# A longer early block table built from one batch less, and the last batch's routing pieces moved later and into the vector engine's expert steps

A Trainium2 kernel in raw Bass, reviewed for correctness before it was run.

## The reference

~~~python
import numpy as np
import jax
import jax.numpy as jnp
def _softmax(x, axis=-1):
    return jax.nn.softmax(x, axis=axis)
def _gelu(x):
    return jax.nn.gelu(x, approximate=True)
def _silu(x):
    return jax.nn.silu(x)
def _sigmoid(x):
    return jax.nn.sigmoid(x)
def _layernorm(x, axis=-1, eps=1e-05):
    m = jnp.mean(x, axis=axis, keepdims=True)
    v = jnp.var(x, axis=axis, keepdims=True)
    return (x - m) / jnp.sqrt(v + eps)
def _scatter_add(tgt, idx, src, axis=0):
    return tgt.at[idx].add(src)
def _segment_sum(src, seg, n):
    return jax.ops.segment_sum(src, seg, n)
kernel_name = 'mk_adaln_d1_jaxref_r8_59bf88'
def setup_inputs(seed: int=0):
    np.random.seed(seed)
    _w = jnp.asarray
    def _L0_attn_setup():
        import math
        import jax, jax.numpy as jnp
        import numpy as np
        HEAD_DIM = 128
        NUM_HEADS = 16
        ROPE_BASE = 10000.0
        def _rope_tables(seq_len, dim, dtype):
            inv_freq = 1.0 / ROPE_BASE ** (jnp.arange(0, dim, 2, dtype=jnp.float32) / dim)
            t = jnp.arange(seq_len, dtype=jnp.float32)
            freqs = jnp.einsum('i,j->ij', t, inv_freq)
            emb = jnp.concatenate([freqs, freqs], axis=-1)
            return (jnp.cos(emb).astype(dtype), jnp.sin(emb).astype(dtype))
        def _rotate_half(x):
            x1, x2 = jnp.split(x, 2, axis=-1)
            return jnp.concatenate([-x2, x1], axis=-1)
        def _apply_rope(x, cos, sin):
            return x * cos[None, :, None, :] + _rotate_half(x) * sin[None, :, None, :]
        key = jax.random.key(seed)
        k1, k2, k3 = jax.random.split(key, 3)
        B, S, dim = (2, 256, 256)
        out_dim = (NUM_HEADS + 2 * NUM_HEADS) * HEAD_DIM
        x = jax.random.normal(k1, (B, S, dim), dtype=jnp.float32)
        w_qkv = jax.random.normal(k2, (out_dim, dim), dtype=jnp.float32) * 0.02
        w_out = jax.random.normal(k3, (dim, NUM_HEADS * HEAD_DIM), dtype=jnp.float32) * 0.02
        return {'x': x, 'w_qkv': w_qkv, 'w_out': w_out}
    _L0_attn_in = _L0_attn_setup()
    def _L0_ffn_setup():
        import jax, jax.numpy as jnp
        import numpy as np
        JITTER_EPS = 0.01
        NUM_EXPERTS = 8
        TOP_K = 2
        HIDDEN = 256
        INTER = 512
        def _routing(logits):
            top2_vals, top2_idx = jax.lax.top_k(logits, TOP_K)
            def one_multiplier(thresh, base_scores, sel):
                factor = jnp.maximum(jnp.abs(logits), thresh)
                jitter_mask = (thresh - logits) / factor > 2.0 * JITTER_EPS
                s = jnp.where(jitter_mask, -jnp.inf, base_scores)
                p = jax.nn.softmax(s, axis=-1)
                return jnp.take_along_axis(p, sel[:, None], axis=-1)
            m1 = one_multiplier(top2_vals[:, 0:1], logits, top2_idx[:, 0])
            sel0_onehot = jax.nn.one_hot(top2_idx[:, 0], logits.shape[-1], dtype=bool)
            scores2 = jnp.where(sel0_onehot, -jnp.inf, logits)
            m2 = one_multiplier(top2_vals[:, 1:2], scores2, top2_idx[:, 1])
            multiplier = jnp.concatenate([m1, m2], axis=-1)
            return (multiplier, top2_idx)
        key = jax.random.key(seed)
        ks = jax.random.split(key, 5)
        B, S = (2, 256)
        hidden_states = jax.random.normal(ks[0], (B, S, HIDDEN), dtype=jnp.float32)
        scale_h = 1.0 / np.sqrt(HIDDEN)
        scale_i = 1.0 / np.sqrt(INTER)
        gate_w = jax.random.normal(ks[1], (NUM_EXPERTS, HIDDEN), dtype=jnp.float32) * scale_h
        w1 = jax.random.normal(ks[2], (NUM_EXPERTS, INTER, HIDDEN), dtype=jnp.float32) * scale_h
        w3 = jax.random.normal(ks[3], (NUM_EXPERTS, INTER, HIDDEN), dtype=jnp.float32) * scale_h
        w2 = jax.random.normal(ks[4], (NUM_EXPERTS, HIDDEN, INTER), dtype=jnp.float32) * scale_i
        return {'hidden_states': hidden_states, 'gate_w': gate_w, 'w1': w1, 'w2': w2, 'w3': w3}
    _L0_ffn_in = _L0_ffn_setup()
    _L0_c = _w((lambda *s: np.random.randn(*s).astype(np.float32) * 0.05)(8, 256))
    _L0_wmod = _w((lambda *s: np.random.randn(*s).astype(np.float32) * 0.05)(256, 6 * 256) * 256 ** (-0.5))
    _d = {'L0_attn_x': _L0_attn_in['x'], 'L0_attn_w_qkv': _L0_attn_in['w_qkv'], 'L0_attn_w_out': _L0_attn_in['w_out'], 'L0_ffn_gate_w': _L0_ffn_in['gate_w'], 'L0_ffn_w1': _L0_ffn_in['w1'], 'L0_ffn_w2': _L0_ffn_in['w2'], 'L0_ffn_w3': _L0_ffn_in['w3'], 'L0_c': _L0_c, 'L0_wmod': _L0_wmod}
    _x0 = _d['L0_attn_x']
    _d['L0_attn_x'] = jax.random.normal(jax.random.fold_in(jax.random.key(seed), 1), (8, 256, 256), dtype=_x0.dtype)
    del _x0
    return _d
def reference(L0_attn_x, L0_attn_w_qkv, L0_attn_w_out, L0_ffn_gate_w, L0_ffn_w1, L0_ffn_w2, L0_ffn_w3, L0_c, L0_wmod):
    def _L0_attn_ref(x, w_qkv, w_out):
        import math
        import jax, jax.numpy as jnp
        import numpy as np
        HEAD_DIM = 128
        NUM_HEADS = 16
        ROPE_BASE = 10000.0
        def _rope_tables(seq_len, dim, dtype):
            inv_freq = 1.0 / ROPE_BASE ** (jnp.arange(0, dim, 2, dtype=jnp.float32) / dim)
            t = jnp.arange(seq_len, dtype=jnp.float32)
            freqs = jnp.einsum('i,j->ij', t, inv_freq)
            emb = jnp.concatenate([freqs, freqs], axis=-1)
            return (jnp.cos(emb).astype(dtype), jnp.sin(emb).astype(dtype))
        def _rotate_half(x):
            x1, x2 = jnp.split(x, 2, axis=-1)
            return jnp.concatenate([-x2, x1], axis=-1)
        def _apply_rope(x, cos, sin):
            return x * cos[None, :, None, :] + _rotate_half(x) * sin[None, :, None, :]
        B, S, _ = x.shape
        H, D = (NUM_HEADS, HEAD_DIM)
        qkv = jnp.einsum('bsd,od->bso', x, w_qkv)
        qkv = qkv.reshape(B, S, 3 * H, D)
        q = qkv[:, :, :H, :]
        k = qkv[:, :, H:2 * H, :]
        v = qkv[:, :, 2 * H:, :]
        cos, sin = _rope_tables(S, D, x.dtype)
        q = _apply_rope(q, cos, sin)
        k = _apply_rope(k, cos, sin)
        scale = 1.0 / math.sqrt(D)
        logits = jnp.einsum('bqhd,bkhd->bhqk', q, k) * scale
        attn = jax.nn.softmax(logits.astype(jnp.float32), axis=-1).astype(logits.dtype)
        out = jnp.einsum('bhqk,bkhd->bqhd', attn, v)
        out = out.reshape(B, S, H * D)
        return jnp.einsum('bso,do->bsd', out, w_out)
    def _L0_ffn_ref(hidden_states, gate_w, w1, w2, w3):
        import jax, jax.numpy as jnp
        import numpy as np
        JITTER_EPS = 0.01
        NUM_EXPERTS = 8
        TOP_K = 2
        HIDDEN = 256
        INTER = 512
        def _routing(logits):
            top2_vals, top2_idx = jax.lax.top_k(logits, TOP_K)
            def one_multiplier(thresh, base_scores, sel):
                factor = jnp.maximum(jnp.abs(logits), thresh)
                jitter_mask = (thresh - logits) / factor > 2.0 * JITTER_EPS
                s = jnp.where(jitter_mask, -jnp.inf, base_scores)
                p = jax.nn.softmax(s, axis=-1)
                return jnp.take_along_axis(p, sel[:, None], axis=-1)
            m1 = one_multiplier(top2_vals[:, 0:1], logits, top2_idx[:, 0])
            sel0_onehot = jax.nn.one_hot(top2_idx[:, 0], logits.shape[-1], dtype=bool)
            scores2 = jnp.where(sel0_onehot, -jnp.inf, logits)
            m2 = one_multiplier(top2_vals[:, 1:2], scores2, top2_idx[:, 1])
            multiplier = jnp.concatenate([m1, m2], axis=-1)
            return (multiplier, top2_idx)
        B, S, H = hidden_states.shape
        x = hidden_states.reshape(-1, H)
        logits = jnp.einsum('th,eh->te', x, gate_w)
        multiplier, top2_idx = _routing(logits)
        out = jnp.zeros_like(x)
        for e in range(NUM_EXPERTS):
            w_e = jnp.sum(multiplier * (top2_idx == e), axis=-1)
            h = jax.nn.silu(x @ w1[e].T) * (x @ w3[e].T)
            out = out + w_e[:, None] * (h @ w2[e].T)
        return out.reshape(B, S, H)
    x = L0_attn_x
    mod = (_silu(L0_c) @ L0_wmod).reshape(L0_c.shape[0], 6, 1, -1)
    sa, ca, ga, sb, cb, gb = (mod[:, 0], mod[:, 1], mod[:, 2], mod[:, 3], mod[:, 4], mod[:, 5])
    ga = (2 * (ga >= 0) - 1) * jnp.maximum(jnp.abs(ga), 0.25)
    gb = (2 * (gb >= 0) - 1) * jnp.maximum(jnp.abs(gb), 0.25)
    h = _layernorm(x, axis=-1) * (1 + ca) + sa
    x = x + ga * _L0_attn_ref(h, L0_attn_w_qkv, L0_attn_w_out)
    h = _layernorm(x, axis=-1) * (1 + cb) + sb
    x = x + gb * _L0_ffn_ref(h, L0_ffn_gate_w, L0_ffn_w1, L0_ffn_w2, L0_ffn_w3)
    return x
_drawn_inputs = setup_inputs
def setup_inputs(seed=0):
    import zlib
    import numpy as np
    out = dict(_drawn_inputs(seed))
    spreads = {}
    factors = {'L0_attn_w_qkv': 4.686, 'L0_attn_w_out': 4.424}
    for name, (base, spread) in spreads.items():
        noise = np.random.default_rng([zlib.crc32(name.encode()), seed]).standard_normal(out[name].shape)
        drawn = base * np.exp(spread * noise) if base else spread * noise
        out[name] = jnp.asarray(drawn.astype(out[name].dtype))
    for name, factor in factors.items():
        out[name] = (out[name] * factor).astype(out[name].dtype)
    return out
~~~

## The kernel before

This version passed the check below.

Parts that the change does not touch are left out, as marked.

~~~python
from contextlib import ExitStack
import concourse.bass as bass
from concourse import mybir
F32 = mybir.dt.float32
F16 = mybir.dt.float16
I32 = mybir.dt.int32
ALU = mybir.AluOpType
ACT = mybir.ActivationFunctionType
AX = mybir.AxisListType
P = 128
B, S, D = 8, 256, 256
H, DH = 16, 128
E, F = 8, 512
T = B * S
NT = T // P
TT = S // P
KT = D // P
NMOD = 6
EPS = 1e-5
GATE_FLOOR = 0.25
W_UP = 64.0
V_UP = 16.0
P_UP = 256.0
O_UP = 16.0
PASSES = ((0, 0), (0, 1), (1, 0))
HQ = 4
NG = H // HQ
FT = F // P
FW = 2 * KT * F + FT * D
FPART = FW // NG
NB = 2 * T // P + E - 1
EARLY = 10
assert ((B - 1) * S * 2 - E * (P - 1)) // P >= EARLY
XS = T + P
XW = D + 2
G_UP = 16.0
FAR = 3.0e38
JITTER = 0.02
M16_AT, EXP_AT, ROUTE_OPS, TABLE_OPS = 13, 14, 26, 23
TABLE_AT = {"count": 0, "experts": 14, "first rows": 17}
CHAIN = {"first": 0, "second": 7, "both": 12, "kept": 15, "weights": 17, "rows": 22}
LATE = ["gate", "add", "statistics", "moments", "normalise", "shift", "transpose", "logits",
        "first", "second", "both", "kept", "weights", "rows", "scatter 0", "scatter 1"]
PREP = ["normalise", "transpose", "modulate", "low half"]
BETWEEN = {-2: ["gate", "add", "statistics", "moments"], -1: ["normalise"], 0: ["shift", "transpose"],
           1: ["logits", "first"], 2: ["second", "both"], 3: ["kept", "weights"],
           4: ["rows", "scatter 0"], 5: ["scatter 1", "count", "tails 0"],
           6: ["experts", "first rows", "tails 1"]}
assert [p for k in BETWEEN for p in BETWEEN[k] if p in LATE] == LATE
TABLE_STAGES = ("count", "experts", "first rows")
TABLE = 24 + E * NT + 2 * NB * E + NT + NB
YR = 2 * (T + 1)
WCOLS = H * 3 * KT * DH
WALL = WCOLS + H * D
NCH = 16
CH = WALL // NCH
ORDER = (0, 1, 2, 3, 12, 4, 5, 6, 7, 13, 8, 9, 10, 14, 11, 15)
STAGES = 3
assert len(ORDER) == NCH and WALL - WCOLS == 4 * CH and WCOLS == 12 * CH
def chunks_before(i):
    if i == -HQ:
        return range(1, STAGES)
    n = STAGES + (i + HQ - 1)
    return range(n, n + 1) if n < NCH else ()
def chunks_for(i):
    heads = min(i + 5, H)
    used = set(range(-(-heads * 3 * KT * DH // CH)))
    if i > 0:
        used |= {12 + n for n in range((i - 1) // (CH // D) + 1)}
    return 1 + max(ORDER.index(n) for n in used)
def build(nc, x, c, wmod, rope, wall, gate_w, fw, table, out, mscr, wscr, xrows, yrows):
    with ExitStack() as ctx:
        def sb(name, shape, dt=F32):
            return ctx.enter_context(nc.sbuf_tensor(name, shape, dt))
        def bank(name):
            return ctx.enter_context(nc.psum_tensor(name, [P, 512], F32))
        def sem(name):
            return ctx.enter_context(nc.semaphore(name))
        arena = sb("arena", [P, E * 2 * FW], F16)
        spans = (2 * WCOLS, 2 * B * KT * S, 2 * H * D, 2 * H * S)
        assert sum(spans) == E * 2 * FW
        cuts = [sum(spans[:i]) for i in range(5)]
        qkv16 = arena[:, cuts[0]:cuts[1]].rearrange("p (a n) -> p a n", a=2)
        hT = arena[:, cuts[1]:cuts[2]].rearrange("p (a b k s) -> p a b k s", a=2, b=B, k=KT)
# ... lines 85 to 88 left out
        xs = sb("xs", [P, NT, D])
        stage = sb("stage", [P, 1 + STAGES, CH])
        split16 = sb("split16", [P, 2, FPART], F16)
        rope_sb = sb("rope_sb", [P, 2, TT * 2 * DH])
# ... lines 93 to 204 left out
        tails, tails_zero, tails_zero_too, coding, coded, code_out, held_done = (
            sem(n) for n in ("tails", "tails_zero", "tails_zero_too", "coding", "coded", "code_out", "held_done"))
        yg_in = [sem(f"yg_in{i}") for i in range(B)]
        gb_in, stored = sem("gb_in"), sem("stored")
        fin_first, fin_both, fin_gated, fin_done = (
            sem(n) for n in ("fin_first", "fin_both", "fin_gated", "fin_done"))
        block = ctx.enter_context(nc.Block())
        def batch_steps(n, step, late, prep, first=None):
            for g in range(NG):
                for j in range(HQ):
                    if first:
                        first(g * HQ + j)
                    step(n * H + (g * HQ + j), j, n, g * HQ + j, g)
                    if late:
                        late(n - 1, LATE[g * HQ + j])
                    if prep and g * HQ + j < len(PREP):
                        prep(n + 1, PREP[g * HQ + j])
        def run_heads(step, late, prep, first, eng):
            for piece in PREP:
                prep(0, piece)
            for i in range(-HQ, 0):
                first(i)
                step(i, i % HQ, 0, i, 0)
            batch_steps(0, step, None, prep, first)
            with eng.Fori(1, B - 1) as n:
                batch_steps(n, step, late, prep)
            batch_steps(B - 1, step, late, None)
            late(B - 1, "project")
        def head_out(half, h):
            return oT[:, half, h, :]
        def weights_chunk(half, n):
            if n * CH < WCOLS:
                return qkv16[:, half, n * CH:(n + 1) * CH]
            first = (n * CH - WCOLS) // D
            return wo16[:, half, first:first + CH // D, :].rearrange("p h n -> p (h n)")
        def exists(i, ahead):
            return not isinstance(i, int) or 0 <= i + ahead < B * H
        def at(i, b, h, ahead):
            if isinstance(i, int):
                return divmod(i + ahead, H)
            if h + ahead < H:
                return b, h + ahead
            return b + 1, h + ahead - H
        def wait(eng, s, value):
            if not (isinstance(value, int) and value <= 0):
                eng.wait_ge(s, value)
        def all_blocks(step, late, eng):
            for k in range(-2, 8):
                step(k, k % 2, (k - k % 2) // 2, k % 4)
                for piece in BETWEEN.get(k, ()):
                    late(B - 1, piece)
            with eng.Fori(2, (NB - 4) // 4) as r:
                for j in range(4):
                    step(r * 4 + j, j % 2, r * 2 + j // 2, j)
            for k in range((NB - 4) // 4 * 4, NB):
                step(k, k % 2, k // 2, k % 4)
        def has(k, ahead):
            return not isinstance(k, int) or 0 <= k + ahead < NB
        def zero_tails(eng, first):
            eng.wait_ge(tails, 1)
            for e in (first, first + 1):
                row = eng.value_load(free_i[0:1, e:e + 1], min_val=e * XS, max_val=e * XS + T)
                eng.dma_start(xrows[bass.ds(row, P), :], zeros[:, :]) \
                    .then_inc(tails_zero if e < E // 2 else tails_zero_too, 16)
        @block.sync
        def _(sp):
            xt = x.rearrange("(t p) n -> p t n", p=P)
            sp.dma_start(xs[:, 0:TT, :], xt[:, 0:TT, :]).then_inc(x_in, 16)
            def chunk_in(n):
                if n >= STAGES:
                    sp.wait_ge(w_lo, n + 1 - STAGES)
                sp.dma_start(stage[:, 1 + n % STAGES, :], wall[:, ORDER[n] * CH:(ORDER[n] + 1) * CH]) \
                    .then_inc(w_in[n % STAGES], 16)
            for n in range(STAGES):
# ... lines 279 to 281 left out
            chunk_in(STAGES + 1)
            sp.dma_start(stage[:, 0, 0:FPART], fw[0, :, 0:FPART]).then_inc(fw_in, 16)
            for n in range(STAGES + 2, 13):
                chunk_in(n)
# ... lines 286 to 290 left out
            def part_out(b, g):
                sp.wait_ge(fw_lo, b * NG + (g + 1))
                dst = wscr[b, :, :, g * FPART:(g + 1) * FPART] if isinstance(b, int) else \
                    wscr[bass.ds(b, 1), :, :, g * FPART:(g + 1) * FPART].squeeze(0)
                sp.dma_start(dst, split16[:, :, :]).then_inc(fw_out, 16)
            def part_in(b, g):
                src = fw[b, :, g * FPART:(g + 1) * FPART] if isinstance(b, int) else \
                    fw[bass.ds(b, 1), :, g * FPART:(g + 1) * FPART].squeeze(0)
                sp.dma_start(stage[:, 0, 0:FPART], src).then_inc(fw_in, 16)
            def next_part(b, g):
                part_out(b, g)
# ... lines 302 to 332 left out
            for j in range(2):
                sp.wait_ge(y_st[j], 16 * ((NB + 1 - j) // 2))
            results = yrows[0:YR].rearrange("(q r) n -> r q n", q=2)
            def fetch(b):
# ... lines 337 to 347 left out
        def _(pool):
# ... lines 349 to 352 left out
            pool.memset(ones16[:, :], 1.0).then_inc(consts, 1)
            pool.dma_start(table_sb[:, :], table).then_inc(scattered, 16)
            pool.wait_ge(consts, 5)
            pool.affine_select(out=ident[:, :], in_=ident[:, :], compare_op=ALU.not_equal, fill=1.0,
# ... lines 357 to 374 left out
            def step(i, j, b, h, g):
# ... lines 376 to 384 left out
                if exists(i, 2):
                    e = ex[:, (j + 2) % 2, :, :]
                    pool.wait_ge(rsummed, i + 3)
                    pool.tensor_tensor(e, e, rsum[:, (j + 2) % 2, :].unsqueeze(2).to_broadcast([P, TT, S]),
                                       ALU.mult).then_inc(normed, 1)
            def late(b, piece):
                if piece == "moments":
                    pool.wait_ge(l2_mv, (b + 1) * (TT + 1))
                    pool.tensor_tensor(rstd[:, 0:TT], mv[:, 0:TT, 1], half_neg[:, 0:TT], ALU.pow) \
                        .then_inc(l2_rstd, 1)
                if piece == "normalise":
                    pool.wait_ge(scattered, b * 64 + 16)
                    pool.wait_ge(l2_z, (b + 1) * TT)
                    pool.wait_ge(m_in, (b + 1) * 16)
                    pool.tensor_tensor(h2[:, :, 0:D], z[:, :, :], mB[:, 2:3, :].to_broadcast([P, TT, D]),
                                       ALU.mult).then_inc(h2_done, 1)
                if piece == "shift":
                    pool.wait_ge(h2_done, b * 2 + 1)
                    pool.tensor_tensor(h2[:, :, 0:D], h2[:, :, 0:D], mB[:, 3:4, :].to_broadcast([P, TT, D]),
                                       ALU.add).then_inc(h2_done, 1)
                if piece in ("tails 0", "tails 1"):
                    zero_tails(pool, 4 + 2 * int(piece[-1]))
# ... lines 407 to 409 left out
                if piece in ("scatter 0", "scatter 1"):
                    q = int(piece[-1])
                    for t in range(TT):
                        pool.indirect_dma_start(
                            xrows, bass.IndirectOffsetOnAxis(ap=slot_i[:, q, t:t + 1], axis=0),
                            h2[:, t, :], None).then_inc(scattered, 16)
            run_heads(step, late, prep, first, pool)
            def put(k, j, r, part):
                if has(k, 0):
# ... lines 419 to 423 left out
                    pool.indirect_dma_start(
                        yrows, bass.IndirectOffsetOnAxis(ap=code_i[:, j:j + 1], axis=0),
                        y_sb[:, j, :], None).then_inc(y_st[j], 16)
            all_blocks(put, late, pool)
            for b in range(B):
# ... lines 429 to 434 left out
        def _(act):
# ... lines 436 to 464 left out
            def step(i, j, b, h, g):
# ... lines 466 to 478 left out
                if exists(i, 0):
                    act.wait_ge(pv_mm, i + 1)
                    act.activation(head_out(0, h), b_pv[:, 0:S], ACT.Copy,
                                   scale=O_UP / (P_UP * V_UP)).then_inc(o_hi, 1)
                if isinstance(i, int) and i < H:
                    chunks(chunks_before(i + 1))
                if j == 0 and exists(i, -1):
                    part_high(b * NG + g - 1)
                if exists(i, 1):
# ... lines 488 to 491 left out
                if exists(i, 2):
# ... lines 493 to 496 left out
                    for t in range(TT):
                        e = act.activation(ex[:, k, t, :], b_s[:, t * S:(t + 1) * S], ACT.Exp,
                                           bias=nmax[:, k, t:t + 1], accum_out=esum[:, k, t:t + 1])
                    e.then_inc(exped, 1)
            def late(b, piece):
                if piece == "project":
                    part_high(B * NG - 1)
                if piece == "transpose":
                    act.wait_ge(h2_t, b + 1)
                    act.activation(h2T[:, :, :], b_ln[:, :].rearrange("p (k s) -> p k s", k=KT), ACT.Copy) \
                        .then_inc(h2_copy, 1)
                if piece in ("tails 0", "tails 1"):
                    zero_tails(act, 2 * int(piece[-1]))
                if piece == "kept":
                    act.wait_ge(rt, b * ROUTE_OPS + EXP_AT)
                    act.activation(ediff[:, :, :, :], diff[:, :, :, :], ACT.Exp).then_inc(rt_exp, 1)
            run_heads(step, late, prep, first, act)
            act.wait_ge(btab_done, 1)
            act.wait_ge(scattered, (B - 1) * 64 + 16)
            def get(k, slot):
                start = act.value_load(btab[0:1, 1, bass.ds(k, 1)], min_val=0, max_val=E * XS - P)
                act.dma_start(xg[:, slot, :], xrows[bass.ds(start, P), :]).then_inc(xg_in[slot], 16)
            get(0, 0)
            get(1, 1)
            def ffn(k, j, r, part):
                if has(k, 2):
                    act.wait_ge(xt_mm, k + 3)
                    wait(act, b_mm, k + 1)
                    act.activation(xT[:, j, 0, :, :], b_t[:, 0:D].rearrange("p (k s) -> p k s", k=KT),
                                   ACT.Copy).then_inc(x_hi, 1)
                if has(k, 4) and not (isinstance(k, int) and EARLY - 4 <= k < EARLY - 2):
                    act.wait_ge(coded, k + 3)
                    get(k + 4, j)
                if has(k, 0):
                    act.wait_ge(gt_mm, k + 1)
                    wait(act, y_mm, k)
                    act.activation(gT[:, 0, :, :], b_pt[:, :].rearrange("p (k s) -> p k s", k=FT), ACT.Copy,
# ... lines 534 to 539 left out
                if has(k, 0):
                    act.wait_ge(y_mm, k + 1)
                    wait(act, y_st[j], r * 16)
                    act.activation(y_sb[:, j, :], b_pv[:, 0:D], ACT.Copy).then_inc(y_out, 1)
                if isinstance(k, int) and k == EARLY - 3:
                    act.wait_ge(coded, EARLY)
                    act.wait_ge(btab_done, 2)
                    act.wait_ge(scattered, B * 64 + 16)
                    act.wait_ge(tails_zero, 16 * (E // 2))
                    act.wait_ge(tails_zero_too, 16 * (E - E // 2))
                    get(EARLY, 0)
                    get(EARLY + 1, 1)
            all_blocks(ffn, late, act)
            for t in range(NT):
                y = yg[:, t // TT, 0, t % TT, :]
# ... lines 555 to 557 left out
        def _(dve):
            def low_half(out, full, scale, hi):
                return dve.scalar_tensor_tensor(out=out, in0=full, scalar=scale, in1=hi,
                                                op0=ALU.mult, op1=ALU.subtract)
            def statistics(a, b):
                before = dve_stats[0]
                for t in range(a, b):
# ... lines 565 to 568 left out
                dve.wait_ge(ln_mv, before + b - a)
                dve.tensor_scalar(mv[:, a:b, 1], mv[:, a:b, 1], EPS, None, ALU.add).then_inc(ln_mv, 1)
                dve_stats[0] += b - a + 1
            dve_stats = [0]
# ... lines 573 to 576 left out
            dve.scalar_tensor_tensor(out=c_tanh[:, :], in0=c_tanh[:, :], scalar=1.0, in1=c_sb[:, :],
                                     op0=ALU.add, op1=ALU.mult).then_inc(c_s, 1)
            dve.wait_ge(c_s, 1)
            dve.tensor_scalar(c_silu[:, :, :], c_tanh[:, :].rearrange("p (k b) -> p k b", k=KT), 0.5, None,
                              ALU.mult).then_inc(c_s, 1)
            mod_ps = b_qk[:, 0:2 * KT * B].rearrange("p (m b) -> p m b", b=B)
            def prep(b, piece):
                if piece == "normalise":
                    dve.wait_ge(ln_rstd, b + 1 if isinstance(b, int) else 3)
                    if not isinstance(b, int) or b > 0:
                        dve.wait_ge(ln_lo, b)
                    for t in range(TT):
                        tile = bass.ds(b * TT + t, 1)
                        dve.tensor_scalar(hmod[:, t, :], xs[:, tile, :].squeeze(1),
                                          mv[:, tile, 0:1].squeeze(1), rstd[:, tile],
                                          ALU.subtract, ALU.mult).then_inc(ln_z, 1)
                    if isinstance(b, int) and b == 0:
                        dve.wait_ge(mod_mm, 1)
# ... lines 595 to 599 left out
                if piece == "modulate":
                    dve.wait_ge(ln_hi, b * KT + KT)
                    for kt in range(KT):
                        dve.tensor_scalar(hmod[:, kt, :], b_ln[:, kt * S:(kt + 1) * S],
                                          modT[:, KT + kt, bass.ds(b, 1)], modT[:, kt, bass.ds(b, 1)],
                                          ALU.mult, ALU.add).then_inc(ln_mod, 1)
            def chunks(places):
                for n in places:
# ... lines 608 to 613 left out
            def first(i):
                chunks(chunks_before(i))
                if i == -2:
                    dve.wait_ge(g_mm, 1)
                    dve.tensor_scalar(m_row[:, 2, :], b_pv[0:B, 0:D], 1.0, None, ALU.add).then_inc(g_done, 1)
                    dve.tensor_copy(m_row[:, 3, :], b_pv[0:B, D:2 * D]).then_inc(g_done, 1)
                if i == -1:
# ... lines 621 to 624 left out
                if i == 0:
# ... lines 626 to 628 left out
                    dve.scalar_tensor_tensor(out=m_row[:, 0:2, :], in0=g_sign[:, :].rearrange("b (k n) -> b k n", k=2),
                                             scalar=-unit, in1=g_abs[:, :].rearrange("b (k n) -> b k n", k=2),
                                             op0=ALU.add, op1=ALU.mult).then_inc(g_done, 1)
                if i == -1:
                    dve.wait_ge(scattered, 16)
                    dve.tensor_copy(base[:, :], t_base)
                    dve.wait_ge(x_rest_in, 16)
                    statistics(TT, 2 * TT)
                if HQ <= i < HQ + B - 2:
                    statistics((i - 2) * TT, (i - 1) * TT)
            qk4 = b_qk[:, :].rearrange("p (a f d) -> p a f d", a=TT * 2, f=2)
            def part_low(part):
                dve.wait_ge(fw_hi, part + 1)
                low_half(split16[:, 1, :], stage[:, 0, 0:FPART], W_UP, split16[:, 0, :]).then_inc(fw_lo, 1)
            def step(i, j, b, h, g):
                if exists(i, 2):
# ... lines 645 to 662 left out
                    low_half(head_out(1, h), b_pv[:, 0:S], O_UP / (P_UP * V_UP), head_out(0, h)) \
                        .then_inc(o_lo, 1)
                if exists(i, 2):
                    dve.wait_ge(s_mm, i + 3)
                    wait(dve, exped, i + 1)
                    dve.tensor_reduce(nmax[:, j % 2, :], b_s[:, :].rearrange("p (t s) -> p t s", t=TT),
                                      AX.X, ALU.max, negate=True).then_inc(maxed, 1)
                if exists(i, 1):
                    dve.wait_ge(pt_hi, i + 2)
                    low_half(pT[:, 1, :, :], b_pt[:, :].rearrange("p (k s) -> p k s", k=KT), P_UP,
                             pT[:, 0, :, :]).then_inc(pt_lo, 1)
                if exists(i, 2):
                    dve.wait_ge(exped, i + 3)
                    wait(dve, normed, i + 1)
                    dve.reciprocal(rsum[:, j % 2, :], esum[:, j % 2, :]).then_inc(rsummed, 1)
                if j == 0 and exists(i, -1):
                    part_low(b * NG + g - 1)
            def table(stage, early):
                steps = [TABLE_AT[stage] + (0 if early else TABLE_OPS)]
                def link(ins):
                    steps[0] += 1
                    ins.then_inc(bt, 1)
                    dve.wait_ge(bt, steps[0])
                first = 0 if early else EARLY
                n = EARLY if early else NB - EARLY
                blocks = slice(first, first + n)
                def over_blocks(v):
                    return v.unsqueeze(1).to_broadcast([P, n, E])
                if stage == "count":
                    link(dve.tensor_tensor(cnt[:, :], base[:, :], t_base, ALU.subtract))
                    ks = slice(1, NT) if early else slice(0, NT)
                    link(dve.tensor_tensor(over[:, :, ks], cnt[:, :].unsqueeze(2).to_broadcast([P, E, ks.stop - ks.start]),
                                           t_thr[:, :, ks], ALU.is_ge if early else ALU.is_gt))
                    link(dve.tensor_reduce(cnt[:, :], over[:, :, ks], AX.X, ALU.add))
                    if not early:
                        link(dve.tensor_tensor(cnt[:, :], cnt[:, :], gone[:, :], ALU.subtract))
                    link(dve.tensor_copy(ends[:, 0, :], cnt[:, :]))
                    q = 0
                    for d in (1, 2, 4):
                        link(dve.tensor_copy(ends[:, 1 - q, 0:d], ends[:, q, 0:d]))
                        link(dve.tensor_tensor(ends[:, 1 - q, d:E], ends[:, q, d:E], ends[:, q, 0:E - d], ALU.add))
                        q = 1 - q
                    assert q == 1
                    link(dve.tensor_tensor(shift[:, :], ends[:, q, :], cnt[:, :], ALU.subtract))
                    if early:
                        link(dve.tensor_scalar(gone[:, :], shift[:, :], -1.0, float(EARLY), ALU.mult, ALU.add))
                        link(dve.scalar_tensor_tensor(out=gone[:, :], in0=gone[:, :], scalar=0.0, in1=cnt[:, :],
                                                      op0=ALU.max, op1=ALU.min))
                    else:
                        link(dve.tensor_tensor(shift[:, :], shift[:, :], gone[:, :], ALU.subtract))
                    link(dve.scalar_tensor_tensor(out=shift[:, :], in0=shift[:, :], scalar=float(P), in1=t_base,
                                                  op0=ALU.mult, op1=ALU.subtract))
                if stage == "experts":
                    link(dve.tensor_tensor(bcmp[:, 0:n, :], t_blk[:, 0:n, :], over_blocks(ends[:, 1, :]), ALU.is_ge))
                    link(dve.tensor_reduce(bexp[:, 0:n], bcmp[:, 0:n, :], AX.X, ALU.add))
                    link(dve.tensor_scalar(bexp[:, 0:n], bexp[:, 0:n], E - 1.0, None, ALU.min))
                if stage == "first rows":
                    link(dve.tensor_tensor(bcmp[:, 0:n, :], t_exp[:, 0:n, :],
                                           bexp[:, 0:n].unsqueeze(2).to_broadcast([P, n, E]), ALU.is_equal))
                    link(dve.tensor_tensor(bcmp[:, 0:n, :], bcmp[:, 0:n, :], over_blocks(shift[:, :]), ALU.mult))
                    link(dve.tensor_reduce(brow[:, 0:n], bcmp[:, 0:n, :], AX.X, ALU.add))
                    link(dve.scalar_tensor_tensor(out=brow[:, 0:n], in0=t_blk[:, 0:n, 0], scalar=float(P),
                                                  in1=brow[:, 0:n], op0=ALU.mult, op1=ALU.subtract))
                    link(dve.tensor_scalar(btab[:, 1, blocks], brow[:, 0:n], base[:, E - 1:E], None, ALU.min))
                    link(dve.tensor_scalar(bfirst[:, blocks], bexp[:, 0:n], -1.0, float(E), ALU.mult, ALU.add))
                    dve.tensor_copy(btab[:, 0, blocks], bexp[:, 0:n]).then_inc(btab_done, 1)
                    assert steps[0] == (TABLE_OPS if early else 2 * TABLE_OPS)
            def late(b, piece):
                tiles = bass.ds(b * TT, TT)
                done = [CHAIN.get(piece, 0)]
                def link(ins):
                    done[0] += 1
                    ins.then_inc(rt, 1)
                    dve.wait_ge(rt, b * ROUTE_OPS + done[0])
                if piece == "project":
                    part_low(B * NG - 1)
                if piece in LATE[-3:] and isinstance(b, int) and b == B - 2:
                    table(TABLE_STAGES[LATE[-3:].index(piece)], early=True)
                if piece in TABLE_STAGES:
                    table(piece, early=False)
                if piece == "gate":
                    dve.wait_ge(o_mm, b + 1)
                    dve.wait_ge(m_in, (b + 1) * 16)
                    dve.tensor_tensor(gated[:, :, :], b_acc[:, :].rearrange("p (t n) -> p t n", t=TT),
                                      mB[:, 0:1, :].to_broadcast([P, TT, D]), ALU.mult) \
                        .then_inc(gate_done, 1)
                if piece == "add":
                    dve.wait_ge(gate_done, b + 1)
                    dve.tensor_tensor(z[:, :, :], xs[:, tiles, :], gated[:, :, :], ALU.add) \
                        .then_inc(x1_done, 1)
                if piece == "statistics":
                    dve.wait_ge(x1_done, b + 1)
                    for t in range(TT):
                        dve.bn_stats(stats[:, t, :], z[:, t, :]).then_inc(l2_stat, 1)
                if piece == "moments":
                    dve.wait_ge(l2_stat, (b + 1) * TT)
                    dve.tensor_tensor(xs[:, tiles, :], xs[:, tiles, :], gated[:, :, :], ALU.add)
                    for t in range(TT):
                        dve.bn_aggr(mv[:, t, :], stats[:, t, :]).then_inc(l2_mv, 1)
                    dve.wait_ge(l2_mv, b * (TT + 1) + TT)
                    dve.tensor_scalar(mv[:, 0:TT, 1], mv[:, 0:TT, 1], EPS, None, ALU.add).then_inc(l2_mv, 1)
                if piece == "normalise":
                    dve.wait_ge(l2_rstd, b + 1)
                    for t in range(TT):
                        dve.tensor_scalar(z[:, t, :], z[:, t, :], mv[:, t, 0:1], rstd[:, t:t + 1],
                                          ALU.subtract, ALU.mult).then_inc(l2_z, 1)
                if piece == "first":
                    dve.wait_ge(logit_mm, b + 1)
                    dve.tensor_scalar(h2[:, :, D], t_token[:, tiles], 1.0, None, ALU.mult)
                    link(dve.tensor_copy(lg[:, 0, :, :], b_ln[:, 0:TT * E].rearrange("p (t e) -> p t e", e=E)))
                if piece in ("first", "second"):
                    q = ("first", "second").index(piece)
                    best = (h2[:, :, D + 1], second[:, :])[q]
                    link(dve.tensor_reduce(top[:, q, :], lg[:, q, :, :], AX.X, ALU.max))
                    link(dve.tensor_tensor(hit[:, :, :], lg[:, q, :, :],
# ... lines 778 to 782 left out
                if piece == "first":
                    link(dve.scalar_tensor_tensor(out=lg[:, 1, :, :], in0=sel[:, 0, :, :], scalar=-FAR,
                                                  in1=lg[:, 0, :, :], op0=ALU.mult, op1=ALU.add))
                topb = top[:, :, :].unsqueeze(3).to_broadcast([P, 2, TT, E])
                if piece == "both":
# ... lines 788 to 797 left out
                ranks = b_ln[:, 32:32 + (TT + 1) * E].rearrange("p (t e) -> p t e", e=E)
                if piece == "weights":
                    dve.wait_ge(rt_exp, b + 1)
                    link(dve.tensor_tensor(keep[:, :, :, :], keep[:, :, :, :], ediff[:, :, :, :], ALU.mult))
                    link(dve.tensor_reduce(psum_[:, :, :], keep[:, :, :, :], AX.X, ALU.add))
                    link(dve.reciprocal(wts[:, :, tiles], psum_[:, :, :]))
                    dve.wait_ge(rank_mm, b + 1)
                    link(dve.tensor_tensor(row[:, :, :], ranks[:, 0:TT, :],
                                           base[:, :].unsqueeze(1).to_broadcast([P, TT, E]), ALU.add))
                    link(dve.tensor_tensor(base[:, :], base[:, :], ranks[:, TT, :], ALU.add))
                    if isinstance(b, int) and b == B - 1:
                        dve.tensor_copy(free_i[:, :], base[:, :]).then_inc(tails, 1)
                if piece == "rows":
                    for q in range(2):
                        link(dve.tensor_tensor(srow[:, q, :, :], sel[:, q, :, :], row[:, :, :], ALU.mult))
                    link(dve.tensor_reduce(slot[:, :, :], srow[:, :, :, :], AX.X, ALU.add))
                    link(dve.tensor_scalar(slot_i[:, :, :], slot[:, :, :], 1.0, None, ALU.mult))
                    assert done[0] == ROUTE_OPS
            run_heads(step, late, prep, first, dve)
            def ffn(k, j, r, part):
                if has(k, 2):
# ... lines 819 to 822 left out
                    dve.scalar_tensor_tensor(out=spare[:, j:j + 1], in0=xg[:, j, D:D + 1], scalar=0.0,
                                             in1=t_spare[:, col], op0=ALU.is_equal, op1=ALU.mult) \
                        .then_inc(coding, 1)
                    dve.wait_ge(coding, k * 2 + 6)
                    dve.scalar_tensor_tensor(out=code[:, col], in0=code[:, col], scalar=xg[:, j, D:D + 1],
                                             in1=spare[:, j:j + 1], op0=ALU.add, op1=ALU.add) \
                        .then_inc(coded, 1)
                    dve.wait_ge(x_hi, k + 3)
                    low_half(xT[:, j, 1, :, :], b_t[:, 0:D].rearrange("p (k s) -> p k s", k=KT), 1.0,
                             xT[:, j, 0, :, :]).then_inc(x_lo, 1)
                if has(k, 0):
                    dve.wait_ge(coded, k + 1)
                    wait(dve, y_st[j], r * 16)
                    dve.tensor_scalar(code_i[:, j:j + 1], code[:, bass.ds(k, 1)], 1.0, None, ALU.mult) \
                        .then_inc(code_out, 1)
                    dve.wait_ge(g_hi, k + 1)
                    low_half(gT[:, 1, :, :], b_pt[:, :].rearrange("p (k s) -> p k s", k=FT),
                             G_UP / (2 * W_UP * W_UP), gT[:, 0, :, :]).then_inc(g_lo, 1)
                if has(k, 1):
                    dve.wait_ge(tanhed, k + 2)
                    wait(dve, gg_done, k + 1)
                    dve.scalar_tensor_tensor(out=ua[:, :], in0=th[:, :], scalar=1.0, in1=b_a[(j + 1) % 2][:, :],
                                             op0=ALU.add, op1=ALU.mult).then_inc(u_done, 1)
                if has(k, 1):
                    dve.wait_ge(u_done, k + 2)
                    dve.wait_ge(b_mm, k + 2)
                    dve.tensor_tensor(gg[:, :], ua[:, :], b_s[:, :], ALU.mult).then_inc(gg_done, 1)
            all_blocks(ffn, late, dve)
            def add_result(b):
                rows = xs[:, b * TT:(b + 1) * TT, :]
                dve.wait_ge(fin_gated, b + 1)
                dve.tensor_tensor(rows, rows, yg[:, b, 1, :, :], ALU.add).then_inc(fin_done, 1)
            for b in range(B):
                for t in range(TT):
                    y = yg[:, b, :, t, :]
                    tile = b * TT + t
                    dve.wait_ge(fin_first, tile + 1)
                    dve.scalar_tensor_tensor(out=y[:, 1, :], in0=y[:, 1, :], scalar=wts[:, 1, tile:tile + 1],
                                             in1=y[:, 0, :], op0=ALU.mult, op1=ALU.add).then_inc(fin_both, 1)
                if b > 0:
                    add_result(b - 1)
            add_result(B - 1)
        @block.tensor
        def _(pe):
            pe.wait_ge(c_s, 2)
            pe.wait_ge(wmod_in, 16)
# ... lines 869 to 902 left out
            def tokens(b, t):
                return lambda a, k: hT[:, a, b, k, t * P:(t + 1) * P] if isinstance(b, int) else \
                    hT[:, a, bass.ds(b, 1), k, t * P:(t + 1) * P].squeeze(1)
            def weights(h, first, step, width):
                start = h * (3 * KT * DH) + first
                return lambda a, k: qkv16[:, a, bass.ds(start + k * step, width)]
# ... lines 909 to 919 left out
            def step(i, j, b, h, g):
# ... lines 921 to 964 left out
                if exists(i, 1):
# ... lines 966 to 971 left out
                    m.then_inc(pt_mm, 1)
            def late(b, piece):
                if piece == "project":
                    project(b * H + H - 1, b, H - 1)
# ... lines 976 to 1000 left out
            def expert(k):
                return pe.value_load(btab[0:1, 0, bass.ds(k, 1)], min_val=0, max_val=E - 1)
            def ffn(k, j, r, part):
                if has(k, 2):
                    pe.wait_ge(xg_in[j], r * 16 + 32)
# ... lines 1006 to 1037 left out
def kernel(**inputs):
# ... lines 1039 to 1064 left out
    table = np.concatenate([np.tile(E - e, TT), e * XS, np.tile(P * np.arange(NT), E),
                            np.repeat(blk, E), np.tile(e, NB)]).astype(np.float32)
    token = np.arange(T, dtype=np.float32).reshape(NT, P).T + 1
    spare = np.arange(NB * P, dtype=np.float32).reshape(NB, P).T + YR - (T + 1)
    table = np.concatenate([np.tile(table, (P, 1)), token, spare], axis=1)
# ... lines 1070 to 1074 left out
    aps = [nc.dram_tensor(k, t.shape, F32, kind="ExternalInput").ap() for k, t in data.items()]
    out = nc.dram_tensor("out_x", (B, S, D), F32, kind="ExternalOutput").ap()
    scratch = [nc.dram_tensor(k, shape, dt, kind="Internal").ap() for k, shape, dt in (
# ... lines 1078 to 1083 left out
~~~

## The change

The change raises the number of expert blocks that can start before routing is complete from 10 to 14, and builds their table from the first six batches, so that its pieces hide under the last batch's attention heads. The table work is cut into five stages, and the last batch's late pieces are spread thinly over expert steps -2 to 10. On the vector engine those pieces now run inside a step, after the low half of `gT` is out and before the gated product, so the tensor engine gets its operand sooner. The static part of the block loop grows by four steps to cover the new boundary.

~~~diff
--- before.py
+++ after.py
@@ -28,27 +28,27 @@
 FT = F // P
 FW = 2 * KT * F + FT * D
 FPART = FW // NG
 NB = 2 * T // P + E - 1
-EARLY = 10
-assert ((B - 1) * S * 2 - E * (P - 1)) // P >= EARLY
+EARLY = 14
+assert ((B - 2) * S * 2 - E * (P - 1)) // P >= EARLY
 XS = T + P
 XW = D + 2
 G_UP = 16.0
 FAR = 3.0e38
 JITTER = 0.02
 M16_AT, EXP_AT, ROUTE_OPS, TABLE_OPS = 13, 14, 26, 23
-TABLE_AT = {"count": 0, "experts": 14, "first rows": 17}
 CHAIN = {"first": 0, "second": 7, "both": 12, "kept": 15, "weights": 17, "rows": 22}
 LATE = ["gate", "add", "statistics", "moments", "normalise", "shift", "transpose", "logits",
         "first", "second", "both", "kept", "weights", "rows", "scatter 0", "scatter 1"]
 PREP = ["normalise", "transpose", "modulate", "low half"]
-BETWEEN = {-2: ["gate", "add", "statistics", "moments"], -1: ["normalise"], 0: ["shift", "transpose"],
-           1: ["logits", "first"], 2: ["second", "both"], 3: ["kept", "weights"],
-           4: ["rows", "scatter 0"], 5: ["scatter 1", "count", "tails 0"],
-           6: ["experts", "first rows", "tails 1"]}
+BETWEEN = {-2: ["gate", "add"], -1: ["statistics", "moments"], 0: ["normalise"], 1: ["shift"],
+           2: ["transpose"], 3: ["logits", "first"], 4: ["second"], 5: ["both"], 6: ["kept", "weights"],
+           7: ["rows", "scatter 0", "count"], 8: ["scatter 1", "sum"],
+           9: ["shifts", "experts", "tails 0"], 10: ["first rows", "tails 1"]}
 assert [p for k in BETWEEN for p in BETWEEN[k] if p in LATE] == LATE
-TABLE_STAGES = ("count", "experts", "first rows")
+TABLE_AT = {"count": (0, 0), "sum": (4, 5), "shifts": (10, 11), "experts": (14, 14), "first rows": (17, 17)}
+EARLY_TABLE = {5: "count", 6: "sum", 7: "shifts", 8: "experts", 14: "first rows"}
 TABLE = 24 + E * NT + 2 * NB * E + NT + NB
 YR = 2 * (T + 1)
 WCOLS = H * 3 * KT * DH
 WALL = WCOLS + H * D
@@ -248,13 +248,14 @@
         def wait(eng, s, value):
             if not (isinstance(value, int) and value <= 0):
                 eng.wait_ge(s, value)
         def all_blocks(step, late, eng):
-            for k in range(-2, 8):
+            for k in range(-2, 12):
                 step(k, k % 2, (k - k % 2) // 2, k % 4)
-                for piece in BETWEEN.get(k, ()):
-                    late(B - 1, piece)
-            with eng.Fori(2, (NB - 4) // 4) as r:
+                if late:
+                    for piece in BETWEEN.get(k, ()):
+                        late(B - 1, piece)
+            with eng.Fori(3, (NB - 4) // 4) as r:
                 for j in range(4):
                     step(r * 4 + j, j % 2, r * 2 + j // 2, j)
             for k in range((NB - 4) // 4 * 4, NB):
                 step(k, k % 2, k // 2, k % 4)
@@ -511,9 +512,9 @@
                     act.wait_ge(rt, b * ROUTE_OPS + EXP_AT)
                     act.activation(ediff[:, :, :, :], diff[:, :, :, :], ACT.Exp).then_inc(rt_exp, 1)
             run_heads(step, late, prep, first, act)
             act.wait_ge(btab_done, 1)
-            act.wait_ge(scattered, (B - 1) * 64 + 16)
+            act.wait_ge(scattered, (B - 2) * 64 + 16)
             def get(k, slot):
                 start = act.value_load(btab[0:1, 1, bass.ds(k, 1)], min_val=0, max_val=E * XS - P)
                 act.dma_start(xg[:, slot, :], xrows[bass.ds(start, P), :]).then_inc(xg_in[slot], 16)
             get(0, 0)
@@ -677,9 +678,9 @@
                     dve.reciprocal(rsum[:, j % 2, :], esum[:, j % 2, :]).then_inc(rsummed, 1)
                 if j == 0 and exists(i, -1):
                     part_low(b * NG + g - 1)
             def table(stage, early):
-                steps = [TABLE_AT[stage] + (0 if early else TABLE_OPS)]
+                steps = [TABLE_AT[stage][0] if early else TABLE_OPS + TABLE_AT[stage][1]]
                 def link(ins):
                     steps[0] += 1
                     ins.then_inc(bt, 1)
                     dve.wait_ge(bt, steps[0])
@@ -696,15 +697,17 @@
                     link(dve.tensor_reduce(cnt[:, :], over[:, :, ks], AX.X, ALU.add))
                     if not early:
                         link(dve.tensor_tensor(cnt[:, :], cnt[:, :], gone[:, :], ALU.subtract))
                     link(dve.tensor_copy(ends[:, 0, :], cnt[:, :]))
+                if stage == "sum":
                     q = 0
                     for d in (1, 2, 4):
                         link(dve.tensor_copy(ends[:, 1 - q, 0:d], ends[:, q, 0:d]))
                         link(dve.tensor_tensor(ends[:, 1 - q, d:E], ends[:, q, d:E], ends[:, q, 0:E - d], ALU.add))
                         q = 1 - q
                     assert q == 1
-                    link(dve.tensor_tensor(shift[:, :], ends[:, q, :], cnt[:, :], ALU.subtract))
+                if stage == "shifts":
+                    link(dve.tensor_tensor(shift[:, :], ends[:, 1, :], cnt[:, :], ALU.subtract))
                     if early:
                         link(dve.tensor_scalar(gone[:, :], shift[:, :], -1.0, float(EARLY), ALU.mult, ALU.add))
                         link(dve.scalar_tensor_tensor(out=gone[:, :], in0=gone[:, :], scalar=0.0, in1=cnt[:, :],
                                                       op0=ALU.max, op1=ALU.min))
@@ -735,11 +738,11 @@
                     ins.then_inc(rt, 1)
                     dve.wait_ge(rt, b * ROUTE_OPS + done[0])
                 if piece == "project":
                     part_low(B * NG - 1)
-                if piece in LATE[-3:] and isinstance(b, int) and b == B - 2:
-                    table(TABLE_STAGES[LATE[-3:].index(piece)], early=True)
-                if piece in TABLE_STAGES:
+                if isinstance(b, int) and b == B - 2 and LATE.index(piece) in EARLY_TABLE:
+                    table(EARLY_TABLE[LATE.index(piece)], early=True)
+                if piece in TABLE_AT:
                     table(piece, early=False)
                 if piece == "gate":
                     dve.wait_ge(o_mm, b + 1)
                     dve.wait_ge(m_in, (b + 1) * 16)
@@ -837,8 +840,11 @@
                         .then_inc(code_out, 1)
                     dve.wait_ge(g_hi, k + 1)
                     low_half(gT[:, 1, :, :], b_pt[:, :].rearrange("p (k s) -> p k s", k=FT),
                              G_UP / (2 * W_UP * W_UP), gT[:, 0, :, :]).then_inc(g_lo, 1)
+                if isinstance(k, int):
+                    for piece in BETWEEN.get(k - 1, ()):
+                        late(B - 1, piece)
                 if has(k, 1):
                     dve.wait_ge(tanhed, k + 2)
                     wait(dve, gg_done, k + 1)
                     dve.scalar_tensor_tensor(out=ua[:, :], in0=th[:, :], scalar=1.0, in1=b_a[(j + 1) % 2][:, :],
@@ -846,9 +852,9 @@
                 if has(k, 1):
                     dve.wait_ge(u_done, k + 2)
                     dve.wait_ge(b_mm, k + 2)
                     dve.tensor_tensor(gg[:, :], ua[:, :], b_s[:, :], ALU.mult).then_inc(gg_done, 1)
-            all_blocks(ffn, late, dve)
+            all_blocks(ffn, None, dve)
             def add_result(b):
                 rows = xs[:, b * TT:(b + 1) * TT, :]
                 dve.wait_ge(fin_gated, b + 1)
                 dve.tensor_tensor(rows, rows, yg[:, b, 1, :, :], ALU.add).then_inc(fin_done, 1)
~~~

## The check

The check is the build for the chip, then a run in the instruction-level simulator with its race detector on. The run must end, and the outputs must be finite and agree with the reference within bounds. The ways it can end:

A. it passes
B. a data race: two accesses to the same memory (SBUF, PSUM or DRAM) that nothing orders, a PSUM bank conflict among them
C. a semaphore race: a wait that different increments can meet, or an increment or clear that is not ordered with a wait and can change what the wait sees
D. deadlock or hang: instructions wait on each other for ever, whether the build finds the cycle, the simulator stops, or the run times out
E. NaN or inf turns up in an output or on the way
F. wrong values: finite, but they differ from the reference by more than the check allows
G. a read of memory that was never written or still holds another tile's data, or an access out of bounds
H. the build refuses the kernel: no space, an operand or instruction that the hardware rules do not allow, or a check of the builder such as low-precision accumulation
I. the chip stops the program with an error

## The review, before the run

**Early bound.** The early "count" runs at LATE index 5 of batch 6. `base` was last updated by batch 5's "weights", so it covers six batches, or 3072 rows. The assert gives (3072 - 8·127)//128 = 16 ≥ 14. Counting uses `is_ge` on `ks = 1..15`; one expert holds at most 1536 rows, or 12 full blocks. Every early block is therefore full, and no tail row is read early. "first rows" at index 14 sees `base` after batch 6, but only as an upper clamp, which early blocks never reach. Late blocks number 39 - 14 = 25, which is enough after `gone` is subtracted.

**Reads of `xrows` against scatters.** `act.wait_ge(scattered, (B - 2) * 64 + 16)` is 400: 16 for the table plus six batches of 64. The DMA page of the Trainium skill warns that DMAs in flight sharing a semaphore can satisfy each other's waits. Here pool's "normalise" waits `b * 64 + 16` before batch 6 can scatter, so 400 can only mean that batches 0 to 5 landed. Scatters of batches 6 and 7 overlap early gets, but they write rows at or beyond the counted ones. The old version had the same kind of overlap with batch 7.

**Table chain.**
- Early: count 4, sum 6 (to 10), shifts 4 (to 14), experts 3 (17), first rows 6 (23).
- Late: count 5, sum 6 (11), shifts 3 (14), experts 3 (17), first rows 6 (23).
- Both match `TABLE_AT` and the closing assert. `ends`, `shift`, `gone` and `bexp` must survive between stages, and no shown code writes them elsewhere.
- `LATE.index("project")` is never evaluated, because `b == B - 2` fails first.

**Block boundary.** Static k is -2..11, `Fori(3, 8)` covers 12..31, and the tail covers 32..38. Gets of blocks 14 and 15 are skipped at k = 10 and 11. They are issued at the end of k = 11 = `EARLY - 3`, still a Python integer. `coded >= 14` is reached in DVE step 11, and act has already waited `xt_mm >= 14` there, so both `xg` slots are free. Everything moved by four, so slot parity and `r*16+32` hold.

**Deadlock.** DVE now runs key k in the middle of step k+1, and the first half of that step needs PE and act to be in step k+1. A PE or act piece at key k must not wait on a DVE piece of the same key.
- act "kept" (6) waits on "both" (5, DVE step 6).
- act "tails" (9, 10) wait on "weights" (6, DVE step 7).
- act's `btab_done >= 2` at the end of step 11 is met by DVE mid-step 11, which needs only `x_hi` and `g_hi`. Both are issued earlier in that act step.
- PE "transpose" (2) needs pool "shift" (1), which needs DVE "normalise" (0, DVE step 1). DVE "first" (3, step 4) needs PE "logits" (3).
- Pool may wait on its own key: "moments", "normalise" and "scatter 0" do. DVE's first half needs only `y_st` from the put two blocks back, already issued. For example, step 8 needs `y_st[0] >= 64`, from puts 0, 2, 4 and 6.

**PSUM.** "gate" reads `b_acc` one step later, and the routing pieces use `b_ln`. The visible expert code names `b_t`, `b_a`, `b_s`, `b_pt` and `b_pv`. That leaves room for both within eight banks, though the allocation of `b_a` is not shown.

**Other.** `btab` columns 14..38 are written while columns 0..13 are read, so they are disjoint. Final `wts` are ordered for act by `btab_done >= 2`. All five late stages and all LATE pieces appear in `BETWEEN` for keys -2..10, and DVE reaches them at k = -1..11.

**Least trust.** The PE piece that issues the rank matmul is not shown. It needs the mask at `M16_AT` = 13, the first operation of "both". In "kept" or "weights" it is safe. In "both" it would stop PE after step 5, while DVE step 6 needs `x_hi >= 9` and so PE's step 6. Act's matching wait sits in "kept", which suggests the safe place. Scratch aliasing and scalar registers for the four extra unrolled steps are lesser doubts.

Chances: A 77%, B 4%, C 2%, D 8%, E 1%, F 3%, G 2%, H 2%, I 1%.

Forecast: A

## The result

The version passed the check.

## An earlier try

An earlier version of this change deadlocked:

~~~text
DeadlockException: Deadlock detected!
simulate(): machine quiescent with 5 timeline(s) still parked — deadlock:
  core 0 I-11858: parked on SemWait { wait: SyncWait { sync_type: semaphore, id: 174, ant_name: Some("xg_in0"), wait_mode: sem_ge_reg, wait_value: None, wait_reg: Some("DVE_tmp_4655") }, receive_overhead_ns: 11 }
  core 0 I-12123: parked on SemWait { wait: SyncWait { sync_type: semaphore, id: 174, ant_name: Some("xg_in0"), wait_mode: sem_ge_reg, wait_value: None, wait_reg: Some("PE_tmp_10114") }, receive_overhead_ns: 12 }
  core 0 I-217: parked on SemWait { wait: SyncWait { sync_type: semaphore, id: 176, ant_name: Some("y_st0"), wait_mode: sem_ge_imm, wait_value: Some(320), wait_reg: None }, receive_overhead_ns: 0 }
  core 0 I-2555: parked on SemWait { wait: SyncWait { sync_type: semaphore, id: 173, ant_name: Some("btab_done"), wait_mode: sem_ge_imm, wait_value: Some(2), wait_reg: None }, receive_overhead_ns: 4 }
  core 0 I-912: parked on SemWait { wait: SyncWait { sync_type: semaphore, id: 186, ant_name: Some("y_out"), wait_mode: sem_ge_reg, wait_value: None, wait_reg: Some("Pool_tmp_909") }, receive_overhead_ns: 8 }
[cut]
~~~

From that version to this one:

~~~diff
--- before.py
+++ after.py
@@ -37,20 +37,20 @@
 FAR = 3.0e38
 JITTER = 0.02
 M16_AT, EXP_AT, ROUTE_OPS, TABLE_OPS = 13, 14, 26, 23
 CHAIN = {"first": 0, "second": 7, "both": 12, "kept": 15, "weights": 17, "rows": 22}
 LATE = ["gate", "add", "statistics", "moments", "normalise", "shift", "transpose", "logits",
         "first", "second", "both", "kept", "weights", "rows", "scatter 0", "scatter 1"]
 PREP = ["normalise", "transpose", "modulate", "low half"]
 BETWEEN = {-2: ["gate", "add"], -1: ["statistics", "moments"], 0: ["normalise"], 1: ["shift"],
            2: ["transpose"], 3: ["logits", "first"], 4: ["second"], 5: ["both"], 6: ["kept", "weights"],
-           7: ["rows", "scatter 0"], 8: ["scatter 1", "count"], 9: ["sum", "tails 0"],
-           10: ["shifts", "experts", "tails 1"], 11: ["first rows"]}
+           7: ["rows", "scatter 0", "count"], 8: ["scatter 1", "sum"],
+           9: ["shifts", "experts", "tails 0"], 10: ["first rows", "tails 1"]}
 assert [p for k in BETWEEN for p in BETWEEN[k] if p in LATE] == LATE
 TABLE_AT = {"count": (0, 0), "sum": (4, 5), "shifts": (10, 11), "experts": (14, 14), "first rows": (17, 17)}
 EARLY_TABLE = {5: "count", 6: "sum", 7: "shifts", 8: "experts", 14: "first rows"}
 TABLE = 24 + E * NT + 2 * NB * E + NT + NB
 YR = 2 * (T + 1)
 WCOLS = H * 3 * KT * DH
 WALL = WCOLS + H * D
 NCH = 16
 CH = WALL // NCH
~~~

## Which parts matter

Each of these was run through the same check:

- the change without its part at lines 32 to 33 (from `EARLY = 10`) of the kernel before: deadlocked ("DeadlockException: Deadlock detected! / simulate(): machine quiescent with 10 timeline(s) still parked — deadlock: /   core 0 I-217: parked on SemWait { wait: SyncWait { sync_type: semaphore, id: 176, ant_name: Some("y_st0"), wait_mode: sem_ge_imm, wait_value: Some(320), wait_reg: None }, receive_overhead_ns: 0 }")

## Why

The riskiest place is the handover from early to late blocks. At the end of step 11 the scalar engine reaches `if isinstance(k, int) and k == EARLY - 3:` and waits `act.wait_ge(btab_done, 2)`. Only after that does it issue `get(EARLY, 0)`, which is block 14. The second `btab_done` comes from the late "first rows" on the vector engine.

There, `for piece in BETWEEN.get(k - 1, ()):` runs key k inside step k+1, so key 10 runs in the middle of step 11. Everything that step needs before the piece comes ahead of the scalar engine's wait:
- Block 13 was fetched in its step 9 by `get(k + 4, j)`.
- `x_hi` and `g_hi` are issued earlier in its step 11.
- `wait(dve, y_st[j], r * 16)` asks for 80, the puts of blocks 1, 3, 5, 7 and 9.

There is no slack. The largest key may be at most EARLY - 4 = 10, and the static range must reach that key plus one: `for k in range(-2, 12):` ends at 11.

The earlier try broke both limits by putting "first rows" at key 11. The vector engine would have issued it in step 12. That is the first trip of `with eng.Fori(3, (NB - 4) // 4) as r:`, where k is not a Python integer, so `if isinstance(k, int):` skips the piece and it is never emitted.

In code order the scalar engine stops at the end of step 11 and the vector engine goes on to step 12. The message agrees: `btab_done` with value 2 is parked, and the vector and tensor engines are parked on `xg_in0` through registers, that is, inside the loop. Step 12 has r = 6, so `pe.wait_ge(xg_in[j], r * 16 + 32)` asks for 128, or eight loads of slot 0. Only the even blocks 0 to 12 had been fetched there, seven loads or 112.

A wider static range alone would emit the piece but, by the code, leave a cycle. Step 12 on the vector engine would wait for block 14, whose fetch stands behind the `btab_done` wait that only step 12 could meet. This variant was not run. The move to key 10, with the four other table stages one key earlier, is the only printed difference between the two versions.

The part left out confirms the coupling. With `EARLY = 10` restored, the scalar engine's wait falls at the end of step 7, while "first rows" stays in vector step 11. Vector step 8 needs block 10, which is fetched behind that wait. The run deadlocked. Its printed message shows only the sync engine's `y_st0`, so the exact parked wait is read from the code.

The early table is safe by counting. Its "count" runs at LATE index 5 of batch 6, before that batch's "weights", so it sees six batches. `assert ((B - 2) * S * 2 - E * (P - 1)) // P >= EARLY` gives 16 >= 14 for any routing. `act.wait_ge(scattered, (B - 2) * 64 + 16)` asks for 400. Batch 6 cannot scatter before the pool engine's "normalise" has waited `b * 64 + 16`, also 400, so 400 means that batches 0 to 5 have landed. Keeping B - 1 in the assert would have let a smaller real margin go unseen.

The chain positions in `TABLE_AT` match the links: early 4, 6, 4, 3, 6 and late 5, 6, 3, 3, 6. The assert guards only the last stage. A position too low in a middle stage would weaken its waits, and one too high would never be met; neither was run.

The evidence does not settle how much slack the unseen tensor pieces have, the allocation of `b_a`, or whether the change saves time.

## On a chip

The pass covers one set of inputs in the simulator; no run on a chip is shown. The PSUM page of the Trainium skill says that accesses by two engines to the same bank and quadrant at once raise an error on the chip, and the printed waits, such as `o_mm`, `logit_mm` and `rank_mm`, come before the vector engine's reads of `b_acc` and `b_ln`; the tensor engine's side is left out. Nothing shown says whether the new spread is faster.

## The review in hindsight

The forecast was right. The deciding step was "act's `btab_done >= 2` at the end of step 11 is met by DVE mid-step 11", together with the note that DVE reaches the pieces "at k = -1..11". These are the two facts that separate this version from the deadlocked try.

One sentence is loose. The step says that mid-step 11 "needs only `x_hi` and `g_hi`", but the step also waits on `y_st[1]` and needs block 13. Both hold, by the five odd puts and by `get(k + 4, j)` in step 9. The review covers them elsewhere: `y_st` in general in the last item of the same list, and block 13 through the wait `xt_mm >= 14` under the block boundary.

The real gap is that the review did not say that the last key sits exactly on its limit; its least trust went to the rank matmul, whose code is not shown. One key later, the piece falls into the `Fori` trip and vanishes. `BETWEEN`, `range(-2, 12)` and `k == EARLY - 3`, read together, show that zero margin before any run.

## What to carry to other kernels

When a schedule table is replayed one step later on one engine, check the largest key against two limits: the last unrolled step, and the step where another engine waits for its result. A piece guarded by `isinstance(k, int)` disappears silently inside a runtime loop, and its increment of the semaphore then never comes. Constants such as `EARLY` and the table's keys must be checked together: here the new keys with the old `EARLY` deadlocked, and so did the new `EARLY` with the last key one too late.
